# A change to a kernel

A Trainium2 kernel in raw Bass. Each change is traced through the code before it is run; then its result is given, and at the end why.

## The inputs

From the reference program:

~~~python
kernel_name = 'mk_conv_preact_d2_conv_nchw384_r2_e15f68'
~~~

The reference program's inputs, by name, type and shape:

~~~text
x: float32 [16, 192, 32, 32]
L0_conv_in_proj_w: float32 [844, 192]
L0_conv_conv_w: float32 [448, 1, 3, 3]
L0_conv_conv_b: float32 [448]
L0_conv_dt_bias: float32 [12]
L0_conv_A_log: float32 [12]
L0_conv_D: float32 [12]
L0_conv_norm_w: float32 [384]
L0_conv_norm_b: float32 [384]
L0_conv_out_proj_w: float32 [192, 384]
L1_conv_W_proj: float32 [416, 192]
L1_conv_b_proj: float32 [416]
L1_conv_A_log: float32 [192, 16]
L1_conv_D: float32 [192]
L1_conv_dt_bias: float32 [192]
L1_conv_W_out: float32 [192, 192]
L1_conv_b_out: float32 [192]
~~~

## The kernel

This version passes the check below. Parts that the changes do not touch are left out, as marked.

~~~python
from contextlib import ExitStack
import concourse.bass as bass
from concourse import mybir
ALU = mybir.AluOpType
ACT = mybir.ActivationFunctionType
F32 = mybir.dt.float32
BF16 = mybir.dt.bfloat16
AX_X = mybir.AxisListType.X
P = 128
B, C, H, W = 16, 192, 32, 32
L = H * W
Q = 128
NCH = L // Q
CB_ = C - P
GROUP = 6
NG = C // GROUP
GEPS = 1e-5
LEPS = 1e-5
DI = 384
NS = 32
NH = 12
HD = 32
XM = DI // P
CONVD = DI + 2 * NS
PROJ0 = 2 * DI + 2 * NS + NH
ZD = DI + NH
HPB = 4
NRB = NH // HPB
MASKED = -1e30
S1 = 16
PROJ1 = 2 * C + 2 * S1
DG = P // S1
NDG = C // DG
HALF = L // 2
CPH = HALF // Q
UNITS = 2 * NDG
SLOTS = UNITS
FILLS = 9
FILL_AT = (4, 4, 5, 5, 6, 6, 7, 8, 9)
CONV_AT = 6
TAPS = (6, 6, 6, 6, 6, 6, 5, 5, 4, 3, 3, 3, 4)
CONV_GROUPS = ((0, 0), (1, 0), (3, 0), (2, 0), (0, 1), (1, 1), (2, 1))
SSD_AT = 14
SSD_LAST = 9
PRE_AT = SSD_AT + 2 * (NCH - 1) + SSD_LAST
P1_AT = (4, 4, 5, 5, 6, 7)
END_AT = (37, 10)
COL_DB, COL_D, COL_B, COL_C = C, 2 * P, 2 * C, 2 * C + P
WCOLS = 2 * C + 2 * P
PIECE = (0, 2)
MID = 1
P1_TILES = (("dA", 0), ("xdB", 0), ("xdB", 1), ("xA", 0), ("B", 0), ("C", 0), ("dA", 1), ("xA", 1), ("B", 1), ("C", 1))
EARLY = 6
RING = 4
HRING = 3
CRING = 3
MID_STORE_AT = 8
YQ = 2
YG = NDG // YQ
class Signal:
    def __init__(self, sem, per_image):
        self.sem, self.per_image = sem, per_image
    def at(self, n, k):
        return n * self.per_image + k
class Steps:
    def __init__(self, eng, raised, n):
        self.eng, self.raised, self.n, self.done = eng, raised, n, 0
    def __call__(self, ins):
        self.done += 1
        ins.then_inc(self.raised.sem, 1)
        self.eng.wait_ge(self.raised.sem, self.raised.at(self.n, self.done))
def build(nc, scratch, x_d, inw_d, cw_d, cb_d, dtb_d, alog0_d, d0_d, nw_d, nb_d, outw_d,
          wp_d, bp_d, alog1_d, d1_d, dtb1_d, wo_d, bo_d, out_d):
    with ExitStack() as ctx:
        def sb(name, shape, dt=F32):
            return ctx.enter_context(nc.sbuf_tensor(name, shape, dt))
        def sem(name):
            return ctx.enter_context(nc.semaphore(name))
        def sig(name, per_image):
            return Signal(sem(name), per_image)
        bank = [ctx.enter_context(nc.psum_tensor(f"bank{i}", [P, 512], F32)) for i in range(8)]
        B_GATE, B_OUT, B_YSUM = 0, 1, 2
        B_XY, B_CBT, B_STATE = 3, 4, 5
        B_YT, B_LAST = (6, 0), (7, 1)
        FILL_BANKS = (3, 4, 5)
        B_CSUM = 3
        ROW_BANKS = (6, 6, 7)
# ... lines 88 to 161 left out
        xcm = [sb(f"xcm{p}", [P, 3, HALF]) for p in range(2)]
        brep = [sb(f"brep{p}", [P, L]) for p in range(2)]
        crep = [sb(f"crep{p}", [P, L]) for p in range(2)]
        delta = sb("delta", [P, 3, HALF])
        u1 = sb("u1", [P, 3, HALF])
        drep = sb("drep", [P, RING, HALF])
# ... lines 168 to 227 left out
        z_ps = sig("z_ps", NCH)
        gated = sig("gated", NCH)
        o0_ps = sig("o0_ps", NCH)
        x1_ready = sig("x1_ready", 2 * NCH)
        p1_ps = sig("p1_ps", 10)
        p1_copied = sig("p1_copied", 10)
        spe_ready = sig("spe_ready", 2)
        spl_ready = sig("spl_ready", 2)
        delta_ready = sig("delta_ready", 2)
        u1_first = sig("u1_first", 1)
        u1_second = sig("u1_second", 1)
        kept_first = sig("kept_first", 16 * 6)
        kept_second = sig("kept_second", 16 * 2)
        delta_read = [sig(f"delta_read{k}", 16 * UNITS // RING) for k in range(RING)]
        u_read = [sig(f"u_read{k}", 16 * UNITS // RING) for k in range(RING)]
        w_made = sig("w_made", UNITS)
        decay_ready = sig("decay_ready", UNITS)
        scanned = sig("scanned", UNITS)
# ... lines 246 to 260 left out
        def bc(ap, shape):
            return ap.to_broadcast(shape)
        def chunk_at(s, stage):
            c, odd = divmod(s - SSD_AT - stage, 2)
            return c if not odd and 0 <= c < NCH else -1
        def passes(eng, run):
            run(-1, 1, False, False, True)
            run(0, 0, True, False, True)
            with eng.Fori(0, (B - 2) // 2) as i:
                run(2 * i + 1, 1, True, True, True)
                run(2 * i + 2, 0, True, True, True)
            run(B - 1, 1, True, True, False)
            run(B, 0, False, True, False)
# ... lines 274 to 311 left out
        def _(sp):
            n = [0]
            def load(dst, src):
                sp.dma_start(dst, src, allow_slow_non_contiguous=True).then_inc(s_wload, 16)
                n[0] += 1
            def load_x(k):
                sp.dma_start(xa[:, :], x_d[k, 0:P, :]).then_inc(x_loaded.sem, 16)
                sp.dma_start(xb[:, :], x_d[k, P:C, :]).then_inc(x_loaded.sem, 16)
# ... lines 320 to 342 left out
            for h in range(2):
                load(d1c[h * CB_:(h + 1) * CB_, 1:2], d1_d[P:C].rearrange("(p a) -> p a", a=1))
            sp.wait_ge(s_const, 1)
            load(boc[:, 0:1], bo_d[0:P].rearrange("(p a) -> p a", a=1))
            load(boc[0:CB_, 1:2], bo_d[P:C].rearrange("(p a) -> p a", a=1))
# ... lines 348 to 353 left out
            assert n[0] == NLOADS, n
            def keep(par, which, src, piece, done):
                if piece == MID:
                    for h in range(2):
                        sp.dma_start(scratch[par, which, P:C, h * HALF:(h + 1) * HALF],
                                     src[h * CB_:(h + 1) * CB_, MID, :]).then_inc(done.sem, 16)
                else:
                    h = piece // 2
                    sp.dma_start(scratch[par, which, 0:P, h * HALF:(h + 1) * HALF], src[:, piece, :]).then_inc(done.sem, 16)
            def read_repeated(b, i, par, prev):
                hf, g = i // NDG, i % NDG
                if i == 0:
                    sp.wait_ge(kept_first.sem, kept_first.at(b, 16 * 6))
                elif i >= RING or prev:
                    sp.wait_ge(scanned.sem, scanned.at(b, i - RING + 1))
                for which, (dst, read) in enumerate(((drep, delta_read), (urep, u_read))):
                    if which == 1 and i == NDG - 1:
                        sp.wait_ge(kept_second.sem, kept_second.at(b, 16 * 2))
                    src = scratch[par, which, g * DG:(g + 1) * DG, hf * HALF:(hf + 1) * HALF]
                    sp.dma_start(dst[:, i % RING, :], bc(src.unsqueeze(0), [S1, DG, HALF])).then_inc(read[i % RING].sem, 16)
            def traffic(b, par, scan, end, first, load_next):
                for s in range(SLOTS):
                    if end and s == END_AT[1] + CPH + RING + 1:
                        sp.wait_ge(out_ready.sem, out_ready.at(b - 1, NCH))
                        sp.dma_start(out_d[b - 1, 0:P, :], x1a[1 - par][:, :]).then_inc(stored.sem, 16)
                        sp.dma_start(out_d[b - 1, P:C, :], x1b[1 - par][:, :]).then_inc(stored.sem, 16)
                    if scan:
                        if s == MID_STORE_AT:
                            sp.wait_ge(delta_ready.sem, delta_ready.at(b, 2))
                            keep(par, 0, delta, 2, kept_second)
                            sp.wait_ge(u1_second.sem, u1_second.at(b, 1))
                            keep(par, 1, u1, 2, kept_second)
                        read_repeated(b, s, par, end)
                    if load_next and s == PRE_AT + RING:
                        sp.wait_ge(x1_ready.sem, x1_ready.at(b + 1, 2 * NCH))
                        load_x(b + 2)
                if first:
                    sp.wait_ge(delta_ready.sem, delta_ready.at(b + 1, 1))
                    for piece in (0, MID):
                        keep(1 - par, 0, delta, piece, kept_first)
                    sp.wait_ge(u1_first.sem, u1_first.at(b + 1, 1))
                    for piece in (0, MID):
                        keep(1 - par, 1, u1, piece, kept_first)
            traffic(-1, 1, False, False, True, True)
            traffic(0, 0, True, False, True, True)
            with sp.Fori(0, (B - 4) // 2) as i:
                traffic(2 * i + 1, 1, True, True, True, True)
                traffic(2 * i + 2, 0, True, True, True, True)
            traffic(B - 3, 1, True, True, True, True)
            traffic(B - 2, 0, True, True, True, False)
            traffic(B - 1, 1, True, True, False, False)
            traffic(B, 0, False, True, False, False)
            sp.wait_ge(stored.sem, B * 32)
        @block.gpsimd
        def _(pool):
            done = [0]
            def made_before(ins):
                done[0] += 1
                ins.then_inc(s_pool, 1)
                pool.wait_ge(s_pool, done[0])
            made_before(nc.gpsimd.memset(wt1b[CB_:CB_ + 2, :], 0.0))
            nc.gpsimd.memset(boc[:, :], 0.0).then_inc(s_const, 1)
            pool.wait_ge(s_const, 1)
            made_before(nc.gpsimd.memset(xnb[CB_:CB_ + 2, :], 1.0))
            for t in (ident, identb, maskneg):
# ... lines 419 to 442 left out
            def group_rstd(n, g):
                pool.wait_ge(gve_ready.sem, gve_ready.at(n, g + 1))
                nc.gpsimd.tensor_tensor(gr[:, :], gv[:, :], neghalf[:, :], ALU.pow).then_inc(grstd_ready.sem, 1)
            def scaled_x(n, c):
                pool.wait_ge(xt_copied.sem, xt_copied.at(n, c + 1))
                if c == 0:
                    pool.wait_ge(wend_ready.sem, wend_ready.at(n, 1))
                if c >= 2:
                    pool.wait_ge(state_ps.sem, state_ps.at(n, c - 1))
                nc.gpsimd.tensor_tensor(xw[:, c % 2, :].rearrange("p (h d) -> p h d", d=HD),
                                        xtok[:, c % 2, 0:DI].rearrange("p (h d) -> p h d", d=HD),
                                        bc(wend[:, c, :].unsqueeze(2), [P, NH, HD]), ALU.mult).then_inc(xw_ready.sem, 1)
            def attention(n, c, h0, h1):
                pool.wait_ge(row_exp.sem, row_exp.at(n, NRB * c + h1 // HPB))
                pool.wait_ge(cbt_copied.sem, cbt_copied.at(n, c + 1))
                a = att[:, c % 2, h0:h1, :]
                nc.gpsimd.tensor_tensor(a, a, bc(cbt[:, c % 2, :].unsqueeze(1), [P, h1 - h0, Q]),
                                        ALU.mult).then_inc(att_ready.sem, 1)
            def layer_rstd(n, c):
                pool.wait_ge(lve_ready.sem, lve_ready.at(n, c + 1))
                nc.gpsimd.tensor_tensor(lrs[:, c % 2:c % 2 + 1], lve[:, c % 2:c % 2 + 1], neghalf[:, 0:1],
                                        ALU.pow).then_inc(lrs_ready.sem, 1)
            def first_block(n, s):
                if s == 3:
                    group_rstd(n, 0)
                c = chunk_at(s, 1)
                if c >= 0:
                    if c < NCH - 1:
                        scaled_x(n, c)
                    attention(n, c, 0, HPB)
                c = chunk_at(s, 2)
                if c >= 0:
                    attention(n, c, HPB, NH)
                c = chunk_at(s, 4)
                if c >= 0:
                    layer_rstd(n, c)
                if s == PRE_AT + 3:
                    group_rstd(n, 1)
            def second_half(n, s, par):
                if s == 4:
                    pool.wait_ge(delta_ready.sem, delta_ready.at(n, 2))
                    nc.gpsimd.tensor_tensor(u1[:, 2, :], delta[:, 2, :], xcm[par][:, 2, :], ALU.mult).then_inc(u1_second.sem, 1)
            def states_by_c(n, i, par, prev):
                hf = i // NDG
                pool.wait_ge(scanned.sem, scanned.at(n, i + 1))
                if i == 0:
                    pool.wait_ge(p1_copied.sem, p1_copied.at(n, EARLY))
                if i == NDG:
                    pool.wait_ge(p1_copied.sem, p1_copied.at(n, 10))
                if i >= CRING or prev:
                    pool.wait_ge(y_sum_ps.sem, y_sum_ps.at(n, i - CRING + 1))
                nc.gpsimd.tensor_tensor(hc[:, i % CRING, :], hst[:, i % HRING, :], crep[par][:, hf * HALF:(hf + 1) * HALF],
                                        ALU.mult).then_inc(hc_ready.sem, 1)
            def run(b, par, scan, end, first):
                for s in range(SLOTS if scan or first else 2):
                    if s < 2:
# ... lines 499 to 508 left out
        def _(act):
# ... lines 510 to 518 left out
            for s0, d in ((0, COL_B), (S1, COL_C)):
                nc.scalar.copy(wt1b[CB_:CB_ + 1, d:d + P].rearrange("p (n d) -> p n d", d=DG),
                               bc(bbc[CB_:CB_ + 1, s0:s0 + S1].unsqueeze(2), [1, S1, DG])).then_inc(s_wev, 1)
            nc.scalar.activation(aneg0[:, :], aneg0[:, :], ACT.Exp).then_inc(s_wev, 1)
            nc.scalar.activation(aneg1[:, :], aneg1[:, :], ACT.Exp).then_inc(s_wev, 1)
# ... lines 524 to 550 left out
            def first_block(n, s, step, par, last, again):
                for k, at in enumerate(FILL_AT):
                    if s == at + 1:
                        copy_fill(n, k)
                if s == 10:
                    act.wait_ge(dtx_ready.sem, dtx_ready.at(n, 1))
                    step(nc.scalar.activation(dte[:, :, :], dtx[:, :, :], ACT.Abs))
                    nc.scalar.activation(dte[:, :, :], dte[:, :, :], ACT.Exp, scale=-1.0).then_inc(dte_ready.sem, 1)
                    act.wait_ge(dte_ready.sem, dte_ready.at(n, 1))
                    nc.scalar.activation(dtl[:, :, :], dte[:, :, :], ACT.Ln, bias=1.0).then_inc(dtl_ready.sem, 1)
                if s == 12:
                    act.wait_ge(csum_ready.sem, csum_ready.at(n, 1))
                    nc.scalar.activation(lndt[:, :, :], lndt[:, :, :], ACT.Ln).then_inc(lndt_ready.sem, 1)
                    nc.scalar.activation(cexp[:, :, :, :], csum[:, :, :, :], ACT.Exp).then_inc(cexp_ready.sem, 1)
                    nc.scalar.activation(wend[:, :, :], wend[:, :, :], ACT.Exp).then_inc(wexp_ready.sem, 1)
                c = chunk_at(s, 6)
                if c >= 0:
                    act.wait_ge(yt_ps.sem, yt_ps.at(n, c + 1))
                    if c >= 2:
                        act.wait_ge(o0_ps.sem, o0_ps.at(n, c - 1))
                    for m in range(XM):
                        ins = nc.scalar.activation(yzt[:, c % 2, m, :], bank[B_CBT][:, (m + 1) * Q:(m + 2) * Q],
                                                   ACT.Identity, bias=nbc[:, m:m + 1], scale=nwc[:, m:m + 1])
                    ins.then_inc(yt_made.sem, 1)
                c = chunk_at(s, 2)
                if c >= 0:
                    exp_rows(n, c, 1)
                    exp_rows(n, c, 2)
                c = chunk_at(s, 1)
                if c >= 0:
                    exp_rows(n, c, 0)
                    act.wait_ge(xt_ps.sem, xt_ps.at(n, c + 1))
                    if c >= 2:
                        act.wait_ge(xw_ready.sem, xw_ready.at(n, c - 1))
                        act.wait_ge(state_ps.sem, state_ps.at(n, c - 1))
                    nc.scalar.copy(xtok[:, c % 2, :], bank[B_XY][:, 0:DI + NS]).then_inc(xt_copied.sem, 1)
                    act.wait_ge(cb_ps.sem, cb_ps.at(n, c + 1))
                    if c >= 2:
                        act.wait_ge(att_ready.sem, att_ready.at(n, 2 * (c - 1)))
                    nc.scalar.copy(cbt[:, c % 2, :], bank[B_CBT][:, 0:Q]).then_inc(cbt_copied.sem, 1)
                for k in range(EARLY):
                    if s == PRE_AT + P1_AT[k] + 1:
                        copy_projected(n, k, par, last, again)
                if s == PRE_AT + 6:
                    softplus_parts(n, 0, step)
            def silu(n, s):
                if s in SILU_AT:
                    half = SILU_AT.index(s)
                    act.wait_ge(conv_done.sem, conv_done.at(n, (4, 7)[half]))
                    for m in range(XM):
                        v = xs[m][:, half * HALF:(half + 1) * HALF]
                        nc.scalar.activation(v, v, ACT.Silu, bias=cb[:, m:m + 1]).then_inc(silu_done.sem, 1)
                    if half == 0:
                        for h in range(2):
                            for k, dst in enumerate((bs, cs_)):
                                r = 64 * h + NS * k
                                nc.scalar.activation(dst[:, h * HALF:(h + 1) * HALF], bcacc[r:r + NS, :], ACT.Silu,
                                                     bias=cb[r:r + NS, XM:XM + 1]).then_inc(silu_done.sem, 1)
                    nc.scalar.preload_act_table_set(EXP_LN)
            def copy_projected(n, k, par, last, again):
                act.wait_ge(p1_ps.sem, p1_ps.at(n, k + 1))
                if k == 0 and last:
                    act.wait_ge(kept_second.sem, kept_second.at(n - 1, 16 * 2))
                if k == 0 and again:
                    act.wait_ge(y1t_copied.sem, y1t_copied.at(n - 2, NCH))
                    act.wait_ge(hc_ready.sem, hc_ready.at(n - 2, UNITS))
                what, h = P1_TILES[k]
                ps = bank[P1_BANKS[k]]
                if what == "xdB":
                    rows_h = slice(h * CB_, (h + 1) * CB_)
                    nc.scalar.copy(xcm[par][rows_h, MID, :], ps[0:CB_, :])
                    nc.scalar.copy(delta[rows_h, MID, :], ps[CB_:P, :]).then_inc(p1_copied.sem, 1)
                else:
                    dst = {"dA": delta[:, PIECE[h], :], "xA": xcm[par][:, PIECE[h], :],
                           "B": brep[par][:, h * HALF:(h + 1) * HALF], "C": crep[par][:, h * HALF:(h + 1) * HALF]}[what]
                    nc.scalar.copy(dst, ps[:, :]).then_inc(p1_copied.sem, 1)
            def softplus_parts(n, h, step):
                cc = slice(0, 2) if h == 0 else slice(2, 3)
                act.wait_ge(p1_copied.sem, p1_copied.at(n, 3 if h == 0 else EARLY + 1))
                act.wait_ge(y_ps.sem, y_ps.at(n, NCH))
                step(nc.scalar.activation(sp_e[:, cc, :], delta[:, cc, :], ACT.Abs))
                nc.scalar.activation(sp_e[:, cc, :], sp_e[:, cc, :], ACT.Exp, scale=-1.0).then_inc(spe_ready.sem, 1)
                act.wait_ge(spe_ready.sem, spe_ready.at(n, h + 1))
                nc.scalar.activation(sp_l[:, cc, :], sp_e[:, cc, :], ACT.Ln, bias=1.0).then_inc(spl_ready.sem, 1)
            def second_half(n, s, par, step):
                for k in (EARLY, EARLY + 1):
                    if s == 1:
                        copy_projected(n, k, par, False, False)
                if s == 1:
                    softplus_parts(n, 1, step)
                for k in (EARLY + 2, EARLY + 3):
                    if s == 2 + k - EARLY - 2:
                        copy_projected(n, k, par, False, False)
            def copy_y(n, q, prev):
                hf, k = q // YQ, q % YQ
                act.wait_ge(y_sum_ps.sem, y_sum_ps.at(n, YG * (q + 1)))
                if q == 0 and prev:
                    act.wait_ge(y1t_ps.sem, y1t_ps.at(n - 1, NCH))
                nc.scalar.copy(y1[:, CPH * hf:CPH * (hf + 1), k * YG * DG:(k + 1) * YG * DG],
                               bank[B_YSUM][:, 0:CPH * YG * DG].rearrange("p (c d) -> p c d", d=YG * DG)).then_inc(y1_copied.sem, 1)
            def finish(n, s, h, par):
                j = s - END_AT[h]
# ... lines 653 to 660 left out
                if 1 <= j <= CPH:
# ... lines 662 to 665 left out
                    nc.scalar.activation(x1b[par][:, t], bank[B_LAST[h]][0:CB_, Q:2 * Q], ACT.Identity,
                                         bias=boc[0:CB_, 1:2]).then_inc(out_ready.sem, 1)
            def run(b, par, scan, end, first):
                step = Steps(act, act_steps, b + 1)
                mid_step = Steps(act, act_mid_steps, b)
                for s in range(SLOTS if scan or first else END_AT[1] + CPH + 1):
                    if scan:
                        read = delta_read[s % RING]
                        act.wait_ge(read.sem, read.at(b, 16 * (s // RING + 1)))
                        if s >= 2 or end:
                            act.wait_ge(scanned.sem, scanned.at(b, s - 1))
                        g = s % NDG
                        nc.scalar.activation(decay[:, s % 2, :], drep[:, s % RING, :], ACT.Exp,
# ... lines 679 to 701 left out
        def _(dve):
# ... lines 703 to 713 left out
            def channel_stats(t, k, n, h):
                return nc.vector.bn_stats(st[0:n, k, h, :], t[:, h * HALF:(h + 1) * HALF])
            def channel_moments():
                nc.vector.memset(spare[:, :], 0.0)
                nc.vector.bn_aggr(mv[:, 0, :], st[:, 0, :, :].rearrange("p a s -> p (a s)")).then_inc(stats_ready.sem, 1)
                nc.vector.bn_aggr(mv[0:CB_, 1, :], st[0:CB_, 1, :, :].rearrange("p a s -> p (a s)")).then_inc(stats_ready.sem, 1)
            def group_deviation(n, g, step):
                dve.wait_ge(gmean_ps.sem, gmean_ps.at(n, g + 1))
                step(nc.vector.tensor_scalar(gm[:, :], bank[3][:, 0:2], 1.0 / GROUP, None, ALU.mult))
                step(nc.vector.tensor_tensor(gd[:, :], mv[:, :, 0], gm[:, :], ALU.subtract))
                step(nc.vector.tensor_tensor(gd[:, :], gd[:, :], gd[:, :], ALU.mult))
                nc.vector.tensor_tensor(gq[:, :], gd[:, :], mv[:, :, 1], ALU.add).then_inc(gdev_ready.sem, 1)
            def group_variance(n, g):
                dve.wait_ge(gvar_ps.sem, gvar_ps.at(n, g + 1))
                nc.vector.tensor_scalar(gv[:, :], bank[4][:, 0:2], 1.0 / GROUP, GEPS, ALU.mult, ALU.add).then_inc(gve_ready.sem, 1)
            def normalise_groups(n, g, ta, tb):
                dve.wait_ge(grstd_ready.sem, grstd_ready.at(n, g + 1))
                nc.vector.tensor_scalar(xna[:, :], ta, gm[:, 0:1], gr[:, 0:1], ALU.subtract, ALU.mult).then_inc(xn_ready.sem, 1)
                nc.vector.tensor_scalar(xnb[0:CB_, :], tb, gm[0:CB_, 1:2], gr[0:CB_, 1:2],
                                        ALU.subtract, ALU.mult).then_inc(xn_ready.sem, 1)
# ... lines 734 to 750 left out
            def softplus(v, e, l, u, out, step):
                step(nc.vector.tensor_scalar(u, e, 1.0, None, ALU.add))
                step(nc.vector.scalar_tensor_tensor(u, u, -1.0, e, ALU.add, ALU.subtract))
                step(nc.vector.tensor_tensor(u, l, u, ALU.subtract))
                return nc.vector.scalar_tensor_tensor(out, v, 0.0, u, ALU.max, ALU.add)
            def carry_state(n, c, step):
                sv = state[:, :].rearrange("p (h d) -> p h d", d=HD)
                dve.wait_ge(state_ps.sem, state_ps.at(n, c + 1))
                if c == 0:
                    nc.vector.tensor_copy(state[:, :], bank[B_STATE][0:NS, 0:DI]).then_inc(state_ready.sem, 1)
                    return
                step(nc.vector.tensor_tensor(sv, sv, bc(cexp[0:NS, 1, c, :].unsqueeze(2), [NS, NH, HD]), ALU.mult))
                nc.vector.tensor_tensor(state[:, :], state[:, :], bank[B_STATE][0:NS, 0:DI], ALU.add).then_inc(state_ready.sem, 1)
            def from_state(n, c):
                dve.wait_ge(inter_ps.sem, inter_ps.at(n, c))
                nc.vector.tensor_tensor(yint[:, c % 2, :].rearrange("p (h d) -> p h d", d=HD),
                                        bank[B_STATE][:, 0:DI].rearrange("p (h d) -> p h d", d=HD),
                                        bc(cexp[:, 0, c, :].unsqueeze(2), [P, NH, HD]), ALU.mult).then_inc(yint_ready.sem, 1)
# ... lines 769 to 783 left out
            def normalise(n, c):
                dve.wait_ge(lrs_ready.sem, lrs_ready.at(n, c + 1))
                nc.vector.tensor_scalar(y0[:, c % 2, :], y0[:, c % 2, :], lmv[:, c % 2, 0:1], lrs[:, c % 2:c % 2 + 1],
                                        ALU.subtract, ALU.mult).then_inc(ynorm_ready.sem, 1)
            def gate(n, c):
                dve.wait_ge(yt_made.sem, yt_made.at(n, c + 1))
                dve.wait_ge(z_ps.sem, z_ps.at(n, c + 1))
                yz = yzt[:, c % 2, :, :].rearrange("p m q -> p (m q)")
                nc.vector.tensor_tensor(yz, yz, bank[B_GATE][:, 0:DI], ALU.mult).then_inc(gated.sem, 1)
            def residual(n, c, par):
                dve.wait_ge(o0_ps.sem, o0_ps.at(n, c + 1))
                t = slice(c * Q, (c + 1) * Q)
                nc.vector.tensor_tensor(x1a[par][:, t], bank[B_OUT][:, 0:Q], xa[:, t], ALU.add).then_inc(x1_ready.sem, 1)
                nc.vector.tensor_tensor(x1b[par][:, t], bank[B_OUT][0:CB_, Q:2 * Q], xb[:, t], ALU.add).then_inc(x1_ready.sem, 1)
# ... lines 798 to 852 left out
            def first_block_later(n, s, step, par, again):
                if s == 0:
                    dve.wait_ge(x_loaded.sem, x_loaded.at(n, 32))
                    for h in range(2):
                        channel_stats(xa, 0, P, h)
                        ins = channel_stats(xb, 1, CB_, h)
                    step(ins)
                    channel_moments()
                if 0 <= s - CONV_AT < len(TAPS):
                    for k in range(sum(TAPS[:s - CONV_AT]), sum(TAPS[:s - CONV_AT + 1])):
                        conv_tap(n, k, step)
                c = chunk_at(s, SSD_LAST)
                if c in (CPH - 1, NCH - 1):
                    h = c // CPH
                    dve.wait_ge(x1_ready.sem, x1_ready.at(n, 2 * (c + 1)))
                    channel_stats(x1a[par], 0, P, h)
                    ins = channel_stats(x1b[par], 1, CB_, h)
                    if h:
                        step(ins)
                        channel_moments()
                if s == PRE_AT + 7:
                    softplus_piece(n, 0, step)
                if s == PRE_AT + 8:
                    dve.wait_ge(delta_ready.sem, delta_ready.at(n, 1))
                    dve.wait_ge(p1_copied.sem, p1_copied.at(n, 4))
                    nc.vector.tensor_tensor(u1[:, 0:2, :], delta[:, 0:2, :], xcm[par][:, 0:2, :], ALU.mult).then_inc(u1_first.sem, 1)
            def softplus_piece(n, h, step):
                cc = slice(0, 2) if h == 0 else slice(2, 3)
                dve.wait_ge(spl_ready.sem, spl_ready.at(n, h + 1))
                d = delta[:, cc, :]
                softplus(d, sp_e[:, cc, :], sp_l[:, cc, :], u1[:, cc, :], d, step).then_inc(delta_ready.sem, 1)
            def inputs(b, i, par):
                hf = i // NDG
                if i == 0:
                    dve.wait_ge(p1_copied.sem, p1_copied.at(b, EARLY))
                if i == NDG:
                    dve.wait_ge(p1_copied.sem, p1_copied.at(b, 10))
                read = u_read[i % RING]
                dve.wait_ge(read.sem, read.at(b, 16 * (i // RING + 1)))
                w = urep[:, i % RING, :]
                nc.vector.tensor_tensor(w, w, brep[par][:, hf * HALF:(hf + 1) * HALF], ALU.mult).then_inc(w_made.sem, 1)
            def scan_unit(n, i, prev):
                hf, g = i // NDG, i % NDG
                dve.wait_ge(decay_ready.sem, decay_ready.at(n, i + 1))
                dve.wait_ge(w_made.sem, w_made.at(n, i + 1))
                if i >= HRING or prev:
                    dve.wait_ge(hc_ready.sem, hc_ready.at(n, i - HRING + 1))
                    if HRING <= i < NDG + HRING:
                        dve.wait_ge(carried.sem, carried.at(n, i - HRING + 1))
                if hf:
                    dve.wait_ge(carried.sem, carried.at(n, g + 1))
                nc.vector.tensor_tensor_scan(hst[:, i % HRING, :], decay[:, i % 2, :], urep[:, i % RING, :],
                                             carry[:, g:g + 1] if hf else 0.0, ALU.mult, ALU.add).then_inc(scanned.sem, 1)
            def run(b, par, scan, end, first):
                step = Steps(dve, dve_steps, b + 1)
                mid_step = Steps(dve, dve_mid_steps, b)
                for s in range(SLOTS if scan or first else END_AT[1] + CPH + 1):
# ... lines 910 to 912 left out
                        if end:
                            scan_unit(b - 1, UNITS - 1, False)
                    elif scan:
                        scan_unit(b, s - 1, end)
                    if scan:
                        inputs(b, s, par)
                        if s == 3:
                            softplus_piece(b, 1, mid_step)
                    if first:
                        first_block_later(b + 1, s, step, 1 - par, end)
                assert not first or step.done == DVE_STEPS, step.done
            passes(dve, run)
        @block.tensor
        def _(pe):
# ... lines 927 to 934 left out
            def mm(out, lhsT, rhs, start, stop):
                return nc.tensor.matmul(out, lhsT, rhs, start=start, stop=stop, skip_group_check=True)
            def group_sum(out, stats):
                for m in range(2):
                    mm(out[:, m:m + 1], ga[:, m * P:(m + 1) * P], stats[0], True, False)
                    ins = mm(out[:, m:m + 1], gb[:, m * P:(m + 1) * P], stats[1], False, True)
                return ins
            def group_means(n, g):
                pe.wait_ge(stats_ready.sem, stats_ready.at(n, 2 * g + 2))
                group_sum(bank[3], (mv[:, 0, 0:1], mv[0:CB_, 1, 0:1])).then_inc(gmean_ps.sem, 1)
            def group_variances(n, g):
                pe.wait_ge(gdev_ready.sem, gdev_ready.at(n, g + 1))
                group_sum(bank[4], (gq[:, 0:1], gq[0:CB_, 1:2])).then_inc(gvar_ps.sem, 1)
# ... lines 948 to 972 left out
            def rows(n, c, r):
                ps = bank[ROW_BANKS[r]]
                for k in range(HPB):
                    h = HPB * r + k
                    nc.tensor.matmul(ps[:, k * Q:(k + 1) * Q], bc(csum[:, 0, c, h:h + 1], [P, P]), ident[:, :],
                                     start=(k == 0), stop=False, is_transpose=True, skip_group_check=True)
                mm(ps[:, :].rearrange("p (h q) -> p h q", q=Q), identb[:, :],
                   bc(maskneg[:, :].unsqueeze(1), [P, HPB, Q]), False, True).then_inc(row_ps.sem, 1)
            def transposed_x(n, c):
                t = slice(c * Q, (c + 1) * Q)
                if c == CPH:
                    pe.wait_ge(silu_done.sem, silu_done.at(n, 2 * XM + 4))
                if c >= 2:
                    pe.wait_ge(y0_ready.sem, y0_ready.at(n, c - 1))
                for m in range(XM):
                    nc.tensor.transpose(bank[B_XY][:, m * P:(m + 1) * P], xs[m][:, t], ident[:, :])
                nc.tensor.transpose(bank[B_XY][:, DI:DI + NS], bs[:, t], ident[0:NS, 0:NS]).then_inc(xt_ps.sem, 1)
            def b_by_c(n, c):
                t = slice(c * Q, (c + 1) * Q)
                if c >= 1:
                    pe.wait_ge(cbt_copied.sem, cbt_copied.at(n, c))
                if c >= 3:
                    pe.wait_ge(yt_made.sem, yt_made.at(n, c - 2))
                mm(bank[B_CBT][:, 0:Q], bs[:, t], cs_[:, t], True, True).then_inc(cb_ps.sem, 1)
            def own_state(n, c):
                pe.wait_ge(xw_ready.sem, xw_ready.at(n, c + 1))
                if c >= 1:
                    pe.wait_ge(yint_ready.sem, yint_ready.at(n, c))
                mm(bank[B_STATE][0:NS, 0:DI], xtok[:, c % 2, DI:DI + NS], xw[:, c % 2, :], True, True).then_inc(state_ps.sem, 1)
            def from_state(n, c):
                pe.wait_ge(state_ready.sem, state_ready.at(n, c))
                mm(bank[B_STATE][:, 0:DI], cs_[:, c * Q:(c + 1) * Q], state[:, :], True, True).then_inc(inter_ps.sem, 1)
# ... lines 1005 to 1017 left out
            def transposed_y(n, c):
                pe.wait_ge(ynorm_ready.sem, ynorm_ready.at(n, c + 1))
                if c + 2 < NCH:
                    pe.wait_ge(cbt_copied.sem, cbt_copied.at(n, c + 3))
                else:
                    pe.wait_ge(yt_made.sem, yt_made.at(n, c))
                for m in range(XM):
                    ins = nc.tensor.transpose(bank[B_CBT][:, (m + 1) * Q:(m + 2) * Q],
                                              y0[:, c % 2, m * P:(m + 1) * P], ident[:, :])
                ins.then_inc(yt_ps.sem, 1)
            def gate(n, c):
                t = slice(c * Q, (c + 1) * Q)
                if c >= 1:
                    pe.wait_ge(gated.sem, gated.at(n, c))
                for m in range(XM):
                    o = bank[B_GATE][:, m * Q:(m + 1) * Q]
                    mm(o, wt0a[:, m * P:(m + 1) * P], xna[:, t], True, False)
                    ins = mm(o, wt0b[:, m * P:(m + 1) * P], xnb[0:CB_, t], False, True)
                ins.then_inc(z_ps.sem, 1)
            def projected(n, c):
                pe.wait_ge(gated.sem, gated.at(n, c + 1))
                if c >= 1:
                    pe.wait_ge(x1_ready.sem, x1_ready.at(n, 2 * c))
                for m, w in enumerate((P, CB_)):
                    for j in range(XM):
                        ins = mm(bank[B_OUT][0:w, m * Q:(m + 1) * Q], wo0[:, j, m * P:m * P + w], yzt[:, c % 2, j, :],
                                 j == 0, j == XM - 1)
                ins.then_inc(o0_ps.sem, 1)
            def first_block(n, s, again):
                if s == 1:
                    if again is not None:
                        pe.wait_ge(p1_copied.sem, p1_copied.at(n - 1, EARLY))
                    group_means(n, 0)
                if s == 2:
                    group_variances(n, 0)
                for k, at in enumerate(FILL_AT):
                    if s == at:
                        if k == 0 and again is not None:
                            pe.wait_ge(p1_copied.sem, p1_copied.at(n - 1, 10))
                        fill(n, k)
                if s == 11:
                    pe.wait_ge(da_ready.sem, da_ready.at(n, 1))
                    pe.wait_ge(fill_copied.sem, fill_copied.at(n, FILLS))
                    w = NCH * NH
                    mm(bank[B_CSUM][:, 0:w], upper[:, :], da0[:, :, :].rearrange("p c h -> p (c h)"), True, True)
                    mm(bank[B_CSUM][:, w:2 * w], ones[:, :], da0[:, :, :].rearrange("p c h -> p (c h)"), True, True).then_inc(cs_ps.sem, 1)
                c = chunk_at(s, 0)
                if c >= 0:
                    if c == 0:
                        pe.wait_ge(silu_done.sem, silu_done.at(n, XM + 4))
                        pe.wait_ge(csum_ready.sem, csum_ready.at(n, 1))
                    b_by_c(n, c)
                    if c >= 1:
                        pe.wait_ge(row_exp.sem, row_exp.at(n, NRB * c - 1))
                    rows(n, c, 0)
                for stage, job in ((2, own_state), (6, gate), (8, projected), (0, transposed_x)):
                    c = chunk_at(s, stage)
                    if c >= 0 and (stage != 2 or c < NCH - 1):
                        job(n, c)
                c = chunk_at(s, 1)
                if c >= 0:
                    if c >= 1:
                        from_state(n, c)
                    pe.wait_ge(row_exp.sem, row_exp.at(n, NRB * c + 1))
                    rows(n, c, 1)
                for stage, job in ((3, chunk_output), (5, transposed_y)):
                    if chunk_at(s, stage) >= 0:
                        job(n, chunk_at(s, stage))
                if c >= 0:
                    if c >= 1:
                        pe.wait_ge(row_exp.sem, row_exp.at(n, NRB * c))
                    rows(n, c, 2)
                if s == PRE_AT + 1:
                    group_means(n, 1)
                if s == PRE_AT + 2:
                    group_variances(n, 1)
                for k in range(EARLY):
                    if s == PRE_AT + P1_AT[k]:
                        if k == 0:
                            pe.wait_ge(xn_ready.sem, xn_ready.at(n, 4))
                        if k == 3 and again is not None:
                            pe.wait_ge(out_ready.sem, out_ready.at(n - 1, CPH))
                        project(n, k)
            def project(n, k):
                what, h = P1_TILES[k]
                o = bank[P1_BANKS[k]]
                c0 = {"xA": 0, "xdB": P, "dA": COL_D, "B": COL_B, "C": COL_C}[what]
                t = slice(h * HALF, (h + 1) * HALF)
                mm(o[:, :], wt1a[:, c0:c0 + P], xna[:, t], True, False)
                mm(o[:, :], wt1b[:, c0:c0 + P], xnb[:, t], False, True).then_inc(p1_ps.sem, 1)
            def second_half(n, s):
                if s == 0:
                    pe.wait_ge(p1_copied.sem, p1_copied.at(n, EARLY))
                    project(n, EARLY)
                    project(n, EARLY + 1)
                if s == 1:
                    project(n, EARLY + 2)
                if s == 2:
                    pe.wait_ge(p1_copied.sem, p1_copied.at(n, EARLY + 1))
                    project(n, EARLY + 3)
            def sum_states(n, i, prev):
                g = i % YG
                if g == 0:
                    q = i // YG
                    if q:
                        pe.wait_ge(y1_copied.sem, y1_copied.at(n, q))
                    elif prev:
                        pe.wait_ge(y1_copied.sem, y1_copied.at(n - 1, 2 * YQ))
                pe.wait_ge(hc_ready.sem, hc_ready.at(n, i + 1))
                for c in range(CPH):
                    o = c * YG * DG + g * DG
                    ins = mm(bank[B_YSUM][:, o:o + DG], hc[:, i % CRING, c * Q:(c + 1) * Q], sel[:, :], True, True)
                ins.then_inc(y_sum_ps.sem, 1)
            def finish(n, s, h, par):
# ... lines 1132 to 1141 left out
                if 1 <= j <= CPH:
# ... lines 1143 to 1160 left out
                    ins.then_inc(o1_ps.sem, 1)
            def run(b, par, scan, end, first):
                for s in range(SLOTS if scan or first else END_AT[1] + CPH + 1):
                    if s < 3:
# ... lines 1165 to 1168 left out
                    if end:
                        if scan and s == END_AT[1]:
                            pe.wait_ge(p1_copied.sem, p1_copied.at(b, 10))
                        finish(b - 1, s, 1, 1 - par)
                        if s == SSD_AT + 5:
# ... lines 1174 to 1181 left out
            passes(pe, run)
EXP_LN = "natural_log_exp_and_others"
NLOADS = 57
PREPS = 8
DVE_STEPS = 95
ACT_STEPS = 2
DVE_MID_STEPS = 3
ACT_MID_STEPS = 1
FILL_TILES = {0: (0, 0), 1: (0, 1), 2: (1, 0), 3: (1, 1), 7: (2, 0), 8: (2, 1)}
SILU_AT = (12, 19)
TINY = 1.1754944e-38
_INS = [("x", (B, C, L)), ("L0_conv_in_proj_w", (PROJ0, C)), ("L0_conv_conv_w", (CONVD, 9)),
        ("L0_conv_conv_b", (CONVD,)), ("L0_conv_dt_bias", (NH,)), ("L0_conv_A_log", (NH,)),
        ("L0_conv_D", (NH,)), ("L0_conv_norm_w", (DI,)), ("L0_conv_norm_b", (DI,)),
# ... lines 1196 to 1198 left out
def kernel(**inputs):
# ... lines 1200 to 1205 left out
    for name, shape in _INS:
        a = _np.ascontiguousarray(inputs[name]).reshape(shape)
        arrays[f"in_{name}_dram"] = a
        args.append(nc.dram_tensor(f"in_{name}_dram", shape, _mybir.dt.from_np(a.dtype), kind="ExternalInput").ap())
    args.append(nc.dram_tensor("out_0_dram", (B, C, L), _mybir.dt.float32, kind="ExternalOutput").ap())
    scratch = nc.dram_tensor("scratch", (2, 2, C, L), _mybir.dt.float32, kind="Internal").ap()
# ... lines 1212 to 1215 left out
~~~

## The check

Each version is built for the chip and then run in the instruction-level simulator with its race detector on. The run must end, and the outputs must be finite and agree with the reference within bounds. A version can fail by a data race, a semaphore race, a deadlock, NaN or inf, wrong values, a read of memory that it has not written, or a refusal by the build. The simulator fills memory that was never written with NaN and refuses most reads of bytes that still belong to an earlier tile.

## Change 1, to the kernel above

~~~diff
--- before.py
+++ after.py
@@ -43,18 +43,19 @@
 SSD_AT = 14
 SSD_LAST = 9
 PRE_AT = SSD_AT + 2 * (NCH - 1) + SSD_LAST
-P1_AT = (4, 4, 5, 5, 6, 7)
+P1_AT = (4, 4, 5, 6, 8, 9, 10)
 END_AT = (37, 10)
 COL_DB, COL_D, COL_B, COL_C = C, 2 * P, 2 * C, 2 * C + P
 WCOLS = 2 * C + 2 * P
 PIECE = (0, 2)
 MID = 1
-P1_TILES = (("dA", 0), ("xdB", 0), ("xdB", 1), ("xA", 0), ("B", 0), ("C", 0), ("dA", 1), ("xA", 1), ("B", 1), ("C", 1))
-EARLY = 6
+P1_TILES = (("dA", 0), ("xA", 0), ("B", 0), ("C", 0), ("xdB", 0), ("xdB", 1), ("dA", 1), ("xA", 1), ("B", 1), ("C", 1))
+K_XA, K_B, K_C, K_MID, K_D2, K_X2 = 2, 3, 4, 6, 7, 8
+K_ALL = len(P1_TILES)
+MID_STORE_AT, LAST_STORE_AT = 6, 8
 RING = 4
 HRING = 3
 CRING = 3
-MID_STORE_AT = 8
 YQ = 2
 YG = NDG // YQ
 class Signal:
@@ -231,12 +232,13 @@
         x1_ready = sig("x1_ready", 2 * NCH)
         p1_ps = sig("p1_ps", 10)
         p1_copied = sig("p1_copied", 10)
-        spe_ready = sig("spe_ready", 2)
-        spl_ready = sig("spl_ready", 2)
-        delta_ready = sig("delta_ready", 2)
+        spe_ready = sig("spe_ready", 3)
+        spl_ready = sig("spl_ready", 3)
+        delta_ready = sig("delta_ready", 3)
         u1_first = sig("u1_first", 1)
-        u1_second = sig("u1_second", 1)
-        kept_first = sig("kept_first", 16 * 6)
+        u1_later = sig("u1_later", 2)
+        kept_first = sig("kept_first", 16 * 2)
+        kept_mid = sig("kept_mid", 16 * 4)
         kept_second = sig("kept_second", 16 * 2)
         delta_read = [sig(f"delta_read{k}", 16 * UNITS // RING) for k in range(RING)]
         u_read = [sig(f"u_read{k}", 16 * UNITS // RING) for k in range(RING)]
@@ -363,10 +365,12 @@
             def read_repeated(b, i, par, prev):
                 hf, g = i // NDG, i % NDG
                 if i == 0:
-                    sp.wait_ge(kept_first.sem, kept_first.at(b, 16 * 6))
+                    sp.wait_ge(kept_first.sem, kept_first.at(b, 16 * 2))
                 elif i >= RING or prev:
                     sp.wait_ge(scanned.sem, scanned.at(b, i - RING + 1))
                 for which, (dst, read) in enumerate(((drep, delta_read), (urep, u_read))):
+                    if which == 1 and i == P // DG - 1:
+                        sp.wait_ge(kept_mid.sem, kept_mid.at(b, 16 * 4))
                     if which == 1 and i == NDG - 1:
                         sp.wait_ge(kept_second.sem, kept_second.at(b, 16 * 2))
                     src = scratch[par, which, g * DG:(g + 1) * DG, hf * HALF:(hf + 1) * HALF]
@@ -378,22 +382,21 @@
                         sp.dma_start(out_d[b - 1, 0:P, :], x1a[1 - par][:, :]).then_inc(stored.sem, 16)
                         sp.dma_start(out_d[b - 1, P:C, :], x1b[1 - par][:, :]).then_inc(stored.sem, 16)
                     if scan:
-                        if s == MID_STORE_AT:
-                            sp.wait_ge(delta_ready.sem, delta_ready.at(b, 2))
-                            keep(par, 0, delta, 2, kept_second)
-                            sp.wait_ge(u1_second.sem, u1_second.at(b, 1))
-                            keep(par, 1, u1, 2, kept_second)
+                        for at, piece, kept in ((MID_STORE_AT, MID, kept_mid), (LAST_STORE_AT, 2, kept_second)):
+                            if s == at:
+                                sp.wait_ge(delta_ready.sem, delta_ready.at(b, piece + 1))
+                                keep(par, 0, delta, piece, kept)
+                                sp.wait_ge(u1_later.sem, u1_later.at(b, piece))
+                                keep(par, 1, u1, piece, kept)
                         read_repeated(b, s, par, end)
                     if load_next and s == PRE_AT + RING:
                         sp.wait_ge(x1_ready.sem, x1_ready.at(b + 1, 2 * NCH))
                         load_x(b + 2)
                 if first:
                     sp.wait_ge(delta_ready.sem, delta_ready.at(b + 1, 1))
-                    for piece in (0, MID):
-                        keep(1 - par, 0, delta, piece, kept_first)
+                    keep(1 - par, 0, delta, 0, kept_first)
                     sp.wait_ge(u1_first.sem, u1_first.at(b + 1, 1))
-                    for piece in (0, MID):
-                        keep(1 - par, 1, u1, piece, kept_first)
+                    keep(1 - par, 1, u1, 0, kept_first)
             traffic(-1, 1, False, False, True, True)
             traffic(0, 0, True, False, True, True)
             with sp.Fori(0, (B - 4) // 2) as i:
@@ -479,14 +482,16 @@
                 if s == PRE_AT + 3:
                     group_rstd(n, 1)
             def second_half(n, s, par):
-                if s == 4:
-                    pool.wait_ge(delta_ready.sem, delta_ready.at(n, 2))
-                    nc.gpsimd.tensor_tensor(u1[:, 2, :], delta[:, 2, :], xcm[par][:, 2, :], ALU.mult).then_inc(u1_second.sem, 1)
+                for piece in (MID, 2):
+                    if s == piece + 1:
+                        pool.wait_ge(delta_ready.sem, delta_ready.at(n, piece + 1))
+                        pool.wait_ge(p1_copied.sem, p1_copied.at(n, (K_MID, K_X2)[piece - 1]))
+                        nc.gpsimd.tensor_tensor(u1[:, piece, :], delta[:, piece, :], xcm[par][:, piece, :], ALU.mult).then_inc(u1_later.sem, 1)
             def states_by_c(n, i, par, prev):
                 hf = i // NDG
                 pool.wait_ge(scanned.sem, scanned.at(n, i + 1))
                 if i == 0:
-                    pool.wait_ge(p1_copied.sem, p1_copied.at(n, EARLY))
+                    pool.wait_ge(p1_copied.sem, p1_copied.at(n, K_C))
                 if i == NDG:
                     pool.wait_ge(p1_copied.sem, p1_copied.at(n, 10))
                 if i >= CRING or prev:
@@ -588,10 +593,10 @@
                     if c >= 2:
                         act.wait_ge(att_ready.sem, att_ready.at(n, 2 * (c - 1)))
                     nc.scalar.copy(cbt[:, c % 2, :], bank[B_CBT][:, 0:Q]).then_inc(cbt_copied.sem, 1)
-                for k in range(EARLY):
+                for k in range(len(P1_AT) - 1):
                     if s == PRE_AT + P1_AT[k] + 1:
                         copy_projected(n, k, par, last, again)
-                if s == PRE_AT + 6:
+                if s == PRE_AT + 5:
                     softplus_parts(n, 0, step)
             def silu(n, s):
                 if s in SILU_AT:
@@ -610,6 +615,7 @@
             def copy_projected(n, k, par, last, again):
                 act.wait_ge(p1_ps.sem, p1_ps.at(n, k + 1))
                 if k == 0 and last:
+                    act.wait_ge(kept_mid.sem, kept_mid.at(n - 1, 16 * 4))
                     act.wait_ge(kept_second.sem, kept_second.at(n - 1, 16 * 2))
                 if k == 0 and again:
                     act.wait_ge(y1t_copied.sem, y1t_copied.at(n - 2, NCH))
@@ -625,22 +631,21 @@
                            "B": brep[par][:, h * HALF:(h + 1) * HALF], "C": crep[par][:, h * HALF:(h + 1) * HALF]}[what]
                     nc.scalar.copy(dst, ps[:, :]).then_inc(p1_copied.sem, 1)
             def softplus_parts(n, h, step):
-                cc = slice(0, 2) if h == 0 else slice(2, 3)
-                act.wait_ge(p1_copied.sem, p1_copied.at(n, 3 if h == 0 else EARLY + 1))
+                cc = slice(h, h + 1)
+                act.wait_ge(p1_copied.sem, p1_copied.at(n, (1, K_MID, K_D2)[h]))
                 act.wait_ge(y_ps.sem, y_ps.at(n, NCH))
                 step(nc.scalar.activation(sp_e[:, cc, :], delta[:, cc, :], ACT.Abs))
                 nc.scalar.activation(sp_e[:, cc, :], sp_e[:, cc, :], ACT.Exp, scale=-1.0).then_inc(spe_ready.sem, 1)
                 act.wait_ge(spe_ready.sem, spe_ready.at(n, h + 1))
                 nc.scalar.activation(sp_l[:, cc, :], sp_e[:, cc, :], ACT.Ln, bias=1.0).then_inc(spl_ready.sem, 1)
             def second_half(n, s, par, step):
-                for k in (EARLY, EARLY + 1):
-                    if s == 1:
+                if s == 0:
+                    softplus_parts(n, MID, step)
+                for k in range(K_MID, K_ALL):
+                    if s == k - K_MID:
                         copy_projected(n, k, par, False, False)
                 if s == 1:
-                    softplus_parts(n, 1, step)
-                for k in (EARLY + 2, EARLY + 3):
-                    if s == 2 + k - EARLY - 2:
-                        copy_projected(n, k, par, False, False)
+                    softplus_parts(n, 2, step)
             def copy_y(n, q, prev):
                 hf, k = q // YQ, q % YQ
                 act.wait_ge(y_sum_ps.sem, y_sum_ps.at(n, YG * (q + 1)))
@@ -870,21 +875,21 @@
                     if h:
                         step(ins)
                         channel_moments()
+                if s == PRE_AT + 6:
+                    softplus_piece(n, 0, step)
                 if s == PRE_AT + 7:
-                    softplus_piece(n, 0, step)
-                if s == PRE_AT + 8:
                     dve.wait_ge(delta_ready.sem, delta_ready.at(n, 1))
-                    dve.wait_ge(p1_copied.sem, p1_copied.at(n, 4))
-                    nc.vector.tensor_tensor(u1[:, 0:2, :], delta[:, 0:2, :], xcm[par][:, 0:2, :], ALU.mult).then_inc(u1_first.sem, 1)
+                    dve.wait_ge(p1_copied.sem, p1_copied.at(n, K_XA))
+                    nc.vector.tensor_tensor(u1[:, 0, :], delta[:, 0, :], xcm[par][:, 0, :], ALU.mult).then_inc(u1_first.sem, 1)
             def softplus_piece(n, h, step):
-                cc = slice(0, 2) if h == 0 else slice(2, 3)
+                cc = slice(h, h + 1)
                 dve.wait_ge(spl_ready.sem, spl_ready.at(n, h + 1))
                 d = delta[:, cc, :]
                 softplus(d, sp_e[:, cc, :], sp_l[:, cc, :], u1[:, cc, :], d, step).then_inc(delta_ready.sem, 1)
             def inputs(b, i, par):
                 hf = i // NDG
                 if i == 0:
-                    dve.wait_ge(p1_copied.sem, p1_copied.at(b, EARLY))
+                    dve.wait_ge(p1_copied.sem, p1_copied.at(b, K_B))
                 if i == NDG:
                     dve.wait_ge(p1_copied.sem, p1_copied.at(b, 10))
                 read = u_read[i % RING]
@@ -916,8 +921,9 @@
                         scan_unit(b, s - 1, end)
                     if scan:
                         inputs(b, s, par)
-                        if s == 3:
-                            softplus_piece(b, 1, mid_step)
+                        for piece in (MID, 2):
+                            if s == piece:
+                                softplus_piece(b, piece, mid_step)
                     if first:
                         first_block_later(b + 1, s, step, 1 - par, end)
                 assert not first or step.done == DVE_STEPS, step.done
@@ -1046,7 +1052,7 @@
             def first_block(n, s, again):
                 if s == 1:
                     if again is not None:
-                        pe.wait_ge(p1_copied.sem, p1_copied.at(n - 1, EARLY))
+                        pe.wait_ge(p1_copied.sem, p1_copied.at(n - 1, K_MID))
                     group_means(n, 0)
                 if s == 2:
                     group_variances(n, 0)
@@ -1091,10 +1097,12 @@
                     group_means(n, 1)
                 if s == PRE_AT + 2:
                     group_variances(n, 1)
-                for k in range(EARLY):
+                for k in range(len(P1_AT)):
                     if s == PRE_AT + P1_AT[k]:
                         if k == 0:
                             pe.wait_ge(xn_ready.sem, xn_ready.at(n, 4))
+                        if k == K_MID:
+                            pe.wait_ge(p1_copied.sem, p1_copied.at(n, K_B))
                         if k == 3 and again is not None:
                             pe.wait_ge(out_ready.sem, out_ready.at(n - 1, CPH))
                         project(n, k)
@@ -1107,14 +1115,14 @@
                 mm(o[:, :], wt1b[:, c0:c0 + P], xnb[:, t], False, True).then_inc(p1_ps.sem, 1)
             def second_half(n, s):
                 if s == 0:
-                    pe.wait_ge(p1_copied.sem, p1_copied.at(n, EARLY))
-                    project(n, EARLY)
-                    project(n, EARLY + 1)
+                    pe.wait_ge(p1_copied.sem, p1_copied.at(n, K_C))
+                    project(n, K_D2)
                 if s == 1:
-                    project(n, EARLY + 2)
+                    pe.wait_ge(p1_copied.sem, p1_copied.at(n, K_MID))
+                    project(n, K_X2)
                 if s == 2:
-                    pe.wait_ge(p1_copied.sem, p1_copied.at(n, EARLY + 1))
-                    project(n, EARLY + 3)
+                    pe.wait_ge(p1_copied.sem, p1_copied.at(n, K_D2))
+                    project(n, K_X2 + 1)
             def sum_states(n, i, prev):
                 g = i % YG
                 if g == 0:
@@ -1185,8 +1193,8 @@
 PREPS = 8
 DVE_STEPS = 95
 ACT_STEPS = 2
-DVE_MID_STEPS = 3
-ACT_MID_STEPS = 1
+DVE_MID_STEPS = 6
+ACT_MID_STEPS = 2
 FILL_TILES = {0: (0, 0), 1: (0, 1), 2: (1, 0), 3: (1, 1), 7: (2, 0), 8: (2, 1)}
 SILU_AT = (12, 19)
 TINY = 1.1754944e-38
~~~

### Trace

1. Hunks in order.
   - Constants: `P1_AT` grows to 7 entries and `P1_TILES` is reordered. `EARLY` becomes `K_*`, and the store slots become 6 and 8.
   - Signals: `spe_ready`, `spl_ready` and `delta_ready` go to 3 per image. `u1_later` (2) replaces `u1_second`. `kept_first` shrinks to 32 and `kept_mid` (64) is new.
   - SP: a wait on `kept_mid` at i = 15; the MID piece is stored at s = 6; `first` stores only piece 0.
   - Pool: `u1` pieces 1 and 2 at s = 2 and 3; `states_by_c` waits `K_C`.
   - ACT: six copies in the first block, softplus in three parts, copies 6 to 9 at s = 0 to 3.
   - DVE: softplus pieces at `PRE_AT + 6`, then s = 1 and 2; `u1` piece 0 alone; `inputs` waits `K_B`.
   - PE: seven early projections, with new waits before 6, 7 and 8. The MID step counts become 6 and 2.

2. Numbers: C = 192, DG = 8, NDG = 24, SLOTS = 48, PRE_AT = 14 + 14 + 9 = 37. PE projects k = 0..6 at s = 41, 41, 42, 43, 45, 46, 47. The last is slot 47 of 48, so it is reached. ACT copies k = 0..5 at s = 42, 42, 43, 44, 46, 47. Copy 6 falls in the next run's `second_half` at s = 0, and 7, 8, 9 at s = 1, 2, 3. Each k is projected once (7, 8, 9 at PE s = 0, 1, 2) and copied once in ascending order, so both signals reach 10 per image.

3. Do the `K_*` thresholds match the new order? The tiles are dA0, xA0, B0, C0, xdB0, xdB1, dA1, xA1, B1, C1. Therefore xA0 is present at count 2, B0 at 3, C0 at 4, both xdB at 6, dA1 at 7 and xA1 at 8. These equal `K_XA`, `K_B`, `K_C`, `K_MID`, `K_D2` and `K_X2`. `inputs` reads half 0 of `brep` after 3 and half 1 after 10. `states_by_c` reads half 0 of `crep` after 4 and half 1 after 10. All reads follow their writers.

4. Softplus order. `softplus_parts(n, 0)` at ACT s = 42 follows copy 0 in that slot and waits for 1. Part 1 at s = 0 waits for 6, which was reached at the previous s = 47. Part 2 at s = 1 waits for 7, and copy 6 was issued at s = 0. `spe_ready` is awaited at 1, 2, 3 in the order it is raised. DVE takes piece 0 at s = 43, piece 1 at s = 1 and piece 2 at s = 2, each behind `spl_ready.at(n, h + 1)`. The printed `softplus` makes three steps, so the mid count is 2 × 3 = 6. ACT makes one step per part, so 2. Both constants agree, and the first-block totals are unchanged.

5. Are `u1` and `delta` safe when DVE's two softplus pieces become three? DVE uses `u1[:, cc, :]` as its temporary, then raises `delta_ready`. Pool overwrites `u1` piece 1 only after `delta_ready.at(n, 2)` and p1_copied 6, and piece 2 after 3 and 8. SP stores delta after `delta_ready.at(b, piece + 1)` and `u1` after `u1_later.at(b, piece)`, which are 1 and 2 in Pool's order. Piece 0 of `u1` is made after `delta_ready` 1 and `K_XA`, and is stored after `u1_first`.

6. Can the next image overwrite pieces still being stored? Copy 0 of image n waits `kept_mid.at(n - 1, 64)` and `kept_second.at(n - 1, 32)`. Later copies follow it on ACT. DVE's temporary writes follow through `spl_ready`. Piece 0's store is complete too: image n-1's scan could not start before SP's wait `kept_first.at(b, 16 * 2)`, and `kept_second` is raised by stores that SP issues after it. The write-after-read hazards close.

7. Scratch reads. Units 0..15 read rows 0..127 of half 0, which is piece 0, under `kept_first` = 2 stores × 16 = 32. At i = 15 the delta read (rows 120..127) goes first, then the wait for `kept_mid`, then the `urep` read. Unit 16 is the first to touch row 128 and comes after the wait. MID stores both halves in four DMAs, giving 64, and this covers units 16..23 and 40..47. At i = 23 `kept_second` is awaited, and unit 24 is the first to read half 1 of rows 0..127. The Trainium skill's DMA page says only the full semaphore increment means that all data landed. Each wait here is for the complete count of its group, and groups of consecutive images do not overlap, since the next group is issued after the earlier one's wait.

8. Could SP stall at s = 6? It needs `delta_ready` 2 (DVE s = 1) and `u1_later` 1 (Pool s = 2). Those need ACT s = 0 and reads of the first few slots, already issued by SP slots 0..3. At s = 8 it needs DVE s = 2, ACT s = 1 (p1_copied 8) and Pool s = 3. ACT copy 7 needs PE's projection at s = 0, which needs p1_copied 4, done at s = 44. Projection 8 waits for 6, done at s = 47, and projection 9 waits for 7, done at ACT s = 0. No cycle appears. The Pool and ACT calls to `second_half` sit in the left-out part of `run`, so their slot conditions are not printed.

9. PSUM reuse is the delicate place: projection 6 now waits for 3 copies instead of 6, and projection 7 for 4. `P1_BANKS` is left out. The old printed code had no copy wait among k = 0..5, which points to six distinct banks. Old projections 6, 7 and 8 waited for 6, so they reuse those banks or take a fresh one, and projection 9 waited for 7, matching reuse of 6's bank. The new thresholds 3, 4, 6, 7 suit banks 6, 7, 8 reusing those of k = 2, 3, 4 in order. That assignment cannot be verified from the print, but nothing printed contradicts it.

10. Other users of those banks. At s = 1 `group_means` on bank 3 follows projections 6, 7, 8 and waits for 6 copies; the old code had the same projections ahead of it and the same count. At s = 2 bank 4 follows projection 9, which waited for 7 in both. Fills still wait for 10. Projection 6 at s = 47 comes after the `out_ready.at(n - 1, CPH)` wait at k = 3 (s = 43), so the finishing work on banks 6 and 7 is behind it. ACT's half-0 finish runs in slots 37..41, before its copy 0 at s = 42, so that wait is met.

11. `sp_e` and `sp_l`: the `y_ps.at(n, NCH)` wait is kept for every part. Piece 1 now lives into the next run, but DVE is done with it at s = 1, earlier than the old piece 2 at s = 3. ACT's `scanned` waits at later slots order any reuse. Operand shapes are the old `slice(2, 3)` kind, already `[P, 1, HALF]`. No buffer is added, and only one more semaphore.

12. Weighing: counts, thresholds, store groups and slots agree in every printed place. The riskiest new access is projection 6 at s = 47, closed by `pe.wait_ge(p1_copied.sem, p1_copied.at(n, K_B))` provided its bank is that of an early tile. For the moved scratch reads, `kept_mid.at(b, 16 * 4)` at i = 15 closes them. The forecast is a pass, with the remaining doubt on the unseen bank table, where a fault would appear as a data race.

Verdict before the run: it passes the check (chance of passing: 84 in 100).

### Result

The version failed with a data race.

~~~text
RaceCondition: Single-core race (core 0)
WRITE(drep) without proper synchronization with prior op READ(drep) which is Activation instruction #485, but this WRITE is only synchronized with Activation instructions through #483. The current op is SDMA packets on HWDGE queue of SP (qSPDynamicHW) engines 0,1,2,3,4,5,6,7,8,9,10,11,12,13,14,15 (#169 on engine 0).
Prior Instruction I-3686 : ACT Activation wait:S[scanned]>=43 out=[dt.float32@decay_set:[[1024, 128], [1, 512]]] in=[dt.float32@drep_set:[[2048, 128], [1, 512]], 0, dt.float32@aneg1_set+20:[[24, 128], [1, 1]], 0] func=ActivationFunctionType.Exp  update:S[decay_ready]++1
Current Instruction I-293 :  SP DMACopy wait:S[kept_first]>=R[SP_tmp_290] out=[dt.float32@drep_set:[[2048, 128], [1, 1], [1, 512]]] in=[dt.float32@scratch_set+393216:[[0, 16], [1024, 8], [1, 512]]] queue=qSPDynamicHW mode=Copy oob_is_err=True cce_op=AluOpType.bypass single_packet=False ant_dge_precooked=False  update:S[delta_read0]+=16
~~~

## Trying a fix

SP's write to `drep` slot 0 is the unit 0 read for image 1: offset 393216 is `par` 1. The earlier ACT read, waiting for `scanned` >= 43, is image 0's decay at s = 44. For i = 0, `read_repeated` waits only for `kept_first`; the `elif` skips `scanned`. Formerly DVE raised `u1_first` at `PRE_AT + 8` = 45, after `scan_unit` 44 in that slot, so the stores implied that `drep` and `urep` were free. The change raises it at `PRE_AT + 7` = 44, after unit 43 only. The repair must order both slot 0 writes after the last readers of those slots, ACT's decay at s = 44 for `drep` and scan 44 for `urep`; ordering both after scan 44 does that. With `if`, i = 0 also waits for `scanned.at(b, -3)`, 45 scans of the earlier image. Moving the multiply back would undo the early start and keep the accidental dependence.

~~~diff
--- before.py
+++ after.py
@@ -367,5 +367,5 @@
                 if i == 0:
                     sp.wait_ge(kept_first.sem, kept_first.at(b, 16 * 2))
-                elif i >= RING or prev:
+                if i >= RING or prev:
                     sp.wait_ge(scanned.sem, scanned.at(b, i - RING + 1))
                 for which, (dst, read) in enumerate(((drep, delta_read), (urep, u_read))):
~~~

Scan 44 waits for `decay_ready` 45, so its completion covers ACT's read of `drep` slot 0 and DVE's own read of `urep` slot 0. Units 1 to 3 already wait for 46 to 48. Image 0 has `prev` false and gains no wait. Scan 44 needs only reads that SP has already issued, so no cycle appears. The remaining risk is a fault hidden behind this one, chiefly in the left-out `P1_BANKS` or in whatever shares storage with `sp_e`. Chance of passing: 82 in 100.

The patched version passed the check.

The pass bears out that unit 0's reload had lost its order after scan 44. The added `scanned` wait restores that order in its own right. It does not test the `drep` and `urep` orders apart, and the patched version was not run on a chip. The patch cures the fault and keeps every part of the change. It gives up only the overlap of unit 0's reads with scan 44 of the image before, which the first kernel did not have either. No other printed place needs the mend.

## Why change 1 failed

A ring slot may be refilled only after its last reader has finished, across an image boundary too. That rule comes from the slot index, since 44 % RING = 0. `scanned` is the signal that shows it, because `scan_unit` itself waits for the decay that read `drep`. Before the change, DVE's queue order put scan 44 ahead of the product behind `u1_first`.

On a chip the same order is missing. The Trainium skill's architecture page calls unsynchronised access to the same memory a real hazard, though no chip run shows damage.

The trace in hindsight. Step 7 went wrong by omission. It checked `kept_first` as a guard on the scratch source (2 × 16 = 32) and never asked what freed the destination, `dst[:, i % RING, :]`.

Step 5 accepted the earlier `u1_first` from its producers alone. Replaying DVE's slot would have shown the loss: `scan_unit(b, s - 1, end)` runs before `first_block_later`, so an earlier slot for the product has one scan fewer ahead of it.

Step 6 asked about overwrites by the next image but covered `delta` and `u1`, not the ring buffers. Its closing sentence, "The write-after-read hazards close", therefore did not hold for `drep` and `urep`. Step 12's sentence that slots agree in every printed place did not hold either, since the new slot of `u1_first` no longer suited the guard at i = 0.

The message does not name `urep` slot 0, and no run tested that buffer alone. The patched version's wait stands before both reads, so it covers it too. The doubt about the PSUM bank table in steps 9 and 12 was not the failure reported, and the patched version passed with that table untouched.

To carry over. When a change moves a signal's raise to an earlier slot, list every buffer whose reuse relied on that signal through queue order, including ring slots crossing from one image to the next, and replay which unit now precedes it.
